# Attention pipeline: a second half-bank for the transposed attention output, and a new order of per-tile work on TensorE, ScalarE and VectorE

A Trainium2 kernel in raw Bass, reviewed for correctness before it was run.

## The reference

~~~python
import numpy as np
import jax
import jax.numpy as jnp
def _softmax(x, axis=-1):
    return jax.nn.softmax(x, axis=axis)
def _gelu(x):
    return jax.nn.gelu(x, approximate=True)
def _silu(x):
    return jax.nn.silu(x)
def _sigmoid(x):
    return jax.nn.sigmoid(x)
def _layernorm(x, axis=-1, eps=1e-05):
    m = jnp.mean(x, axis=axis, keepdims=True)
    v = jnp.var(x, axis=axis, keepdims=True)
    return (x - m) / jnp.sqrt(v + eps)
def _scatter_add(tgt, idx, src, axis=0):
    return tgt.at[idx].add(src)
def _segment_sum(src, seg, n):
    return jax.ops.segment_sum(src, seg, n)
kernel_name = 'mk_flamingo_gated_d1_seqx_r4_559645'
def setup_inputs(seed: int=0):
    np.random.seed(seed)
    _w = jnp.asarray
    def _rec_inputs():
        import jax
        import jax.numpy as jnp
        _rk = jax.random.key(seed)
        x = -0.0002928 + 1 * jax.random.normal(jax.random.fold_in(_rk, 1), (2, 1024, 256), jnp.float32)
        _lenS = 1024 - jax.random.randint(jax.random.fold_in(_rk, 7), (2,), 0, max(1, 1024 // 4) + 1, jnp.int32)
        _lenS2 = 77 - jax.random.randint(jax.random.fold_in(_rk, 8), (2,), 0, max(1, 77 // 4) + 1, jnp.int32)
        _ctx_1024P = jax.random.normal(jax.random.fold_in(_rk, 11), (2, 16, 256), jnp.float32)
        _ctx_1024c = jax.random.dirichlet(jax.random.fold_in(_rk, 511), 0.3 * jnp.ones((16,), jnp.float32), (2, 77))
        _ctx_1024t = jnp.einsum('bsk,bkd->bsd', _ctx_1024c, _ctx_1024P)
        _ctx_1024t = _ctx_1024t * jax.lax.rsqrt(jnp.mean(jnp.square(_ctx_1024t)) + 1e-12) * 0.953939
        ctx_1024 = -1.39393e-06 + 0.999914 * (_ctx_1024t + 0.3 * jax.random.normal(jax.random.fold_in(_rk, 611), (2, 77, 256), jnp.float32))
        _validS = jnp.arange(1024)[None, :] < _lenS[:, None]
        _validS2 = jnp.arange(77)[None, :] < _lenS2[:, None]
        _causal = jnp.tril(jnp.ones((1024, 1024), dtype=bool))
        mask_BxS2_bf0 = jnp.logical_not(jnp.ones((2, 77), dtype=bool))
        _g = jax.random.normal(jax.random.fold_in(_rk, 9001), (2, 1), jnp.float32)
        _g = jnp.sign(_g) * jnp.maximum(jnp.abs(_g), 1.0) + (_g == 0) * 1.0
        g_xattn = _g[0]
        g_ffn = _g[1]
        return (x, ctx_1024, mask_BxS2_bf0, g_xattn, g_ffn)
    x, ctx_1024, mask_BxS2_bf0, g_xattn, g_ffn = _rec_inputs()
    def _L0_xattn_setup():
        import jax, jax.numpy as jnp
        import numpy as np
        D_MODEL = 256
        N_HEADS = 16
        SEQ = 512
        BATCH = 2
        key = jax.random.key(seed)
        ks = jax.random.split(key, 12)
        s = 1.0 / np.sqrt(D_MODEL)
        return {'q_input': jax.random.normal(ks[0], (BATCH, SEQ, D_MODEL), jnp.float32), 'k_input': jax.random.normal(ks[1], (BATCH, SEQ, D_MODEL), jnp.float32), 'v_input': jax.random.normal(ks[2], (BATCH, SEQ, D_MODEL), jnp.float32), 'key_padding_mask': jnp.zeros((BATCH, SEQ), dtype=bool), 'wq': jax.random.normal(ks[3], (D_MODEL, D_MODEL), jnp.float32) * s, 'bq': jnp.zeros((D_MODEL,), jnp.float32), 'wk': jax.random.normal(ks[4], (D_MODEL, D_MODEL), jnp.float32) * s, 'bk': jnp.zeros((D_MODEL,), jnp.float32), 'wv': jax.random.normal(ks[5], (D_MODEL, D_MODEL), jnp.float32) * s, 'bv': jnp.zeros((D_MODEL,), jnp.float32), 'wo': jax.random.normal(ks[6], (D_MODEL, D_MODEL), jnp.float32) * s, 'bo': jnp.zeros((D_MODEL,), jnp.float32)}
    _L0_xattn_all = _L0_xattn_setup()
    _L0_xattn_in = {k: v for k, v in _L0_xattn_all.items() if k in ('wq', 'bq', 'wk', 'bk', 'wv', 'bv', 'wo', 'bo')}
    del _L0_xattn_all
    def _L0_ffn_setup():
        import jax, jax.numpy as jnp
        import numpy as np
        B, S, D, F, E = (4, 512, 256, 1024, 8)
        LN_EPS = 1e-05
        key = jax.random.key(seed)
        ks = jax.random.split(key, 6)
        sc = 0.02
        return {'x': jax.random.normal(ks[0], (B, S, D), dtype=jnp.float32), 'Wr': jax.random.normal(ks[1], (D, E), dtype=jnp.float32) * sc, 'br': jnp.zeros((E,), jnp.float32), 'ln_g': jnp.ones((D,), jnp.float32), 'ln_b': jnp.zeros((D,), jnp.float32), 'W1': jax.random.normal(ks[2], (E, D, F), dtype=jnp.float32) * sc, 'b1': jnp.zeros((E, F), jnp.float32), 'W2': jax.random.normal(ks[3], (E, F, D), dtype=jnp.float32) * sc, 'b2': jnp.zeros((E, D), jnp.float32)}
    _L0_ffn_all = _L0_ffn_setup()
    _L0_ffn_in = {k: v for k, v in _L0_ffn_all.items() if k in ('Wr', 'br', 'ln_g', 'ln_b', 'W1', 'b1', 'W2', 'b2')}
    del _L0_ffn_all
    return {'x': x, 'ctx_1024': ctx_1024, 'mask_BxS2_bf0': mask_BxS2_bf0, 'g_xattn': g_xattn, 'g_ffn': g_ffn, 'L0_xattn_wq': _L0_xattn_in['wq'], 'L0_xattn_bq': _L0_xattn_in['bq'], 'L0_xattn_wk': _L0_xattn_in['wk'], 'L0_xattn_bk': _L0_xattn_in['bk'], 'L0_xattn_wv': _L0_xattn_in['wv'], 'L0_xattn_bv': _L0_xattn_in['bv'], 'L0_xattn_wo': _L0_xattn_in['wo'], 'L0_xattn_bo': _L0_xattn_in['bo'], 'L0_ffn_Wr': _L0_ffn_in['Wr'], 'L0_ffn_br': _L0_ffn_in['br'], 'L0_ffn_ln_g': _L0_ffn_in['ln_g'], 'L0_ffn_ln_b': _L0_ffn_in['ln_b'], 'L0_ffn_W1': _L0_ffn_in['W1'], 'L0_ffn_b1': _L0_ffn_in['b1'], 'L0_ffn_W2': _L0_ffn_in['W2'], 'L0_ffn_b2': _L0_ffn_in['b2']}
def reference(x, ctx_1024, mask_BxS2_bf0, g_xattn, g_ffn, L0_xattn_wq, L0_xattn_bq, L0_xattn_wk, L0_xattn_bk, L0_xattn_wv, L0_xattn_bv, L0_xattn_wo, L0_xattn_bo, L0_ffn_Wr, L0_ffn_br, L0_ffn_ln_g, L0_ffn_ln_b, L0_ffn_W1, L0_ffn_b1, L0_ffn_W2, L0_ffn_b2):
    import jax
    import jax.numpy as jnp
    def _L0_xattn_ref(q_input, k_input, v_input, key_padding_mask, wq, bq, wk, bk, wv, bv, wo, bo):
        import jax, jax.numpy as jnp
        import numpy as np
        D_MODEL = 256
        N_HEADS = 16
        SEQ = 512
        BATCH = 2
        B, Lq, _ = q_input.shape
        Lk = k_input.shape[1]
        d_head = D_MODEL // N_HEADS
        Q = q_input @ wq.T + bq
        K = k_input @ wk.T + bk
        V = v_input @ wv.T + bv
        Qh = Q.reshape(B, Lq, N_HEADS, d_head).transpose(0, 2, 1, 3)
        Kh = K.reshape(B, Lk, N_HEADS, d_head).transpose(0, 2, 1, 3)
        Vh = V.reshape(B, Lk, N_HEADS, d_head).transpose(0, 2, 1, 3)
        scores = jnp.einsum('bhqd,bhkd->bhqk', Qh, Kh) / jnp.sqrt(jnp.float32(d_head))
        causal = jnp.arange(Lk)[None, :] > jnp.arange(Lq)[:, None]
        scores = jnp.where(causal[None, None], -jnp.inf, scores)
        scores = jnp.where(key_padding_mask[:, None, None, :], -jnp.inf, scores)
        probs = jnp.where(jnp.all(jnp.isinf(scores)), jnp.full_like(scores, 1.0 / Lk), jax.nn.softmax(scores, axis=-1))
        out = jnp.einsum('bhqk,bhkd->bhqd', probs, Vh)
        out = out.transpose(0, 2, 1, 3).reshape(B, Lq, D_MODEL)
        return out @ wo.T + bo
    def _L0_ffn_ref(x, Wr, br, ln_g, ln_b, W1, b1, W2, b2):
        import jax, jax.numpy as jnp
        import numpy as np
        B, S, D, F, E = (4, 512, 256, 1024, 8)
        LN_EPS = 1e-05
        tokens_shape = x.shape[:-1]
        xt = x.reshape(-1, x.shape[-1])
        router_logits = xt @ Wr + br
        router_probs = jax.nn.softmax(router_logits, axis=-1)
        gates = jnp.max(router_probs, axis=-1, keepdims=True)
        idx = jnp.argmax(router_probs, axis=-1)
        onehot = jax.nn.one_hot(idx, E, dtype=xt.dtype)
        mu = jnp.mean(xt, axis=-1, keepdims=True)
        var = jnp.mean(jnp.square(xt - mu), axis=-1, keepdims=True)
        xn = (xt - mu) * jax.lax.rsqrt(var + LN_EPS) * ln_g + ln_b
        h = jnp.einsum('te,td,edf->tf', onehot, xn, W1) + b1[idx]
        h = jax.nn.relu(h)
        y = jnp.einsum('te,tf,efd->td', onehot, h, W2) + b2[idx]
        y = y * gates
        return y.reshape(tokens_shape + (y.shape[-1],))
    x = x + jnp.tanh(g_xattn[0]) * _L0_xattn_ref(_layernorm(x, axis=-1), ctx_1024, ctx_1024, mask_BxS2_bf0, L0_xattn_wq, L0_xattn_bq, L0_xattn_wk, L0_xattn_bk, L0_xattn_wv, L0_xattn_bv, L0_xattn_wo, L0_xattn_bo)
    x = x + jnp.tanh(g_ffn[0]) * _L0_ffn_ref(_layernorm(x, axis=-1), L0_ffn_Wr, L0_ffn_br, L0_ffn_ln_g, L0_ffn_ln_b, L0_ffn_W1, L0_ffn_b1, L0_ffn_W2, L0_ffn_b2)
    return x
_drawn_inputs = setup_inputs
def setup_inputs(seed=0):
    import zlib
    import numpy as np
    out = dict(_drawn_inputs(seed))
    spreads = {'L0_xattn_bq': (0.0, 0.416),
     'L0_xattn_bk': (0.0, 2.0),
     'L0_xattn_bv': (0.0, 0.1),
     'L0_xattn_bo': (0.0, 0.1),
     'L0_ffn_br': (0.0, 0.312),
     'L0_ffn_ln_g': (1.0, 0.6),
     'L0_ffn_ln_b': (0.0, 2.0),
     'L0_ffn_b1': (0.0, 0.8),
     'L0_ffn_b2': (0.0, 0.449)}
    factors = {}
    for name, (base, spread) in spreads.items():
        noise = np.random.default_rng([zlib.crc32(name.encode()), seed]).standard_normal(out[name].shape)
        drawn = base * np.exp(spread * noise) if base else spread * noise
        out[name] = jnp.asarray(drawn.astype(out[name].dtype))
    for name, factor in factors.items():
        out[name] = (out[name] * factor).astype(out[name].dtype)
    return out
~~~

## The kernel before

This version passed the check below.

Parts that the change does not touch are left out, as marked.

~~~python
from contextlib import ExitStack
import concourse.bass as bass
from concourse import mybir
F32 = mybir.dt.float32
F32R = mybir.dt.float32r
BF16 = mybir.dt.bfloat16
I32 = mybir.dt.int32
U8 = mybir.dt.uint8
ALU = mybir.AluOpType
ACT = mybir.ActivationFunctionType
AX = mybir.AxisListType
B, S, D = 2, 1024, 256
H, DH = 16, 16
LK = 77
E, F = 8, 1024
T = B * S
NT = T // 128
TPB = NT // B
NS = NT + E - 1
NC = 10
HK = H * LK
PW = 260
NEG = -1.0e30
EPS = 1e-5
WARM = (6, 2, 7, 14, 9, 11, 5)
ROUND = 1.5 * 2.0 ** 30
CONST_COLS = [
# ... lines 28 to 31 left out
CONST_AT = {}
# ... lines 33 to 36 left out
CONST_W = _at
# ... lines 38 to 45 left out
def flamingo(nc, x, ctx_in, mask, g_x, g_f, wq, bq, wk, bk, wv, bv, wo, bo,
             Wr, br, ln_g, ln_b, W1, b1, W2, b2, consts, sel, out):
    scratch = nc.dram_tensor("rows_dram", [T, PW], F32, kind="Internal").ap()
    x_rows = x.rearrange("b s d -> (b s) d")
    out_rows = out.rearrange("b s d -> (b s) d")
    with ExitStack() as ctx:
        tiles_only = ExitStack()
        def sb(name, shape, dt=F32, to=ctx):
            return to.enter_context(nc.sbuf_tensor(name, shape, dt))
        def sbt(name, shape, dt=F32):
            return sb(name, shape, dt, tiles_only)
        def sem(name):
            return ctx.enter_context(nc.semaphore(name))
# ... lines 59 to 82 left out
        VB = sbt("VB", [128, B, NC, 51])
# ... lines 84 to 93 left out
        XX = sbt("XX", [128, 4, 128])
        QT = sbt("QT", [128, 2, 128])
        mx = sbt("mx", [128, 2, H])
        Pb = sbt("Pb", [128, 2, NC * 128])
        PT = sbt("PT", [128, 2, NC, 128])
        rden = sbt("rden", [128, 2, H])
        On = sbt("On", [128, D])
        OT = sbt("OT", [128, 2, 128])
# ... lines 102 to 110 left out
        R = PTf.bitcast(BF16)[:, 0:3 * NT * 24].rearrange("p (i v s) -> p i v s", v=3, s=24)
# ... lines 112 to 126 left out
        KT = stage("W2", 2 * LK).rearrange("p (m k) -> p m k", m=2)
        CV = stage("W2", 2 * B * LK).rearrange("p (k b n) -> p k b n", k=2, b=B)
        vnat = stage("W2", B * H * 17, LK).rearrange("p (b h w) -> p b h w", b=B, w=17)
        brow = stage("W2", 128, 8)
        KI = stage("W2", B * LK).rearrange("p (b k) -> p b k", b=B)
# ... lines 132 to 138 left out
        pS = ctx.enter_context(nc.psum_tensor("pS", [128, 4, 512], F32))
        pT = ctx.enter_context(nc.psum_tensor("pT", [128, 2, 512], F32))
        pA = ctx.enter_context(nc.psum_tensor("pA", [128, 512], F32))
        pB = ctx.enter_context(nc.psum_tensor("pB", [128, 512], F32))
        LOADS = ["id", "ctx", "wk", "mr", "bq", "bk", "bv", "x0", "wq", "cst", "x1", "wv", "sel", "x2", "bm", "gx",
# ... lines 144 to 148 left out
        EVENTS = [
# ... lines 150 to 192 left out
        HALVES = ((0, NT // 2), (NT // 2, NT))
# ... lines 194 to 205 left out
        def pr_bank(i):
            return pS[:, 2, 0:256] if i == NT - 2 else pB[:, 0:256]
        def heads(m):
            return pS[:, 2 * m:2 * m + 2, 0:308].rearrange("p n (h k) -> p n h k", h=4)
# ... lines 210 to 213 left out
        NZ = len(zin)
# ... lines 215 to 227 left out
        def _(e):
# ... lines 229 to 249 left out
            load_x(2, 4)
            e.dma_start(selv, sel[0:LK, 0:NC * 128]).then_inc(d["sel"], 16)
            e.dma_start(bmask, sel[:, NC * 128:NC * 179]).then_inc(d["bm"], 16)
            e.dma_start(bob[:, :], bo.partition_broadcast(128)).then_inc(d["bo"], 16)
            e.dma_start(brb[:, :], br.partition_broadcast(128)).then_inc(d["br"], 16)
            e.dma_start(wrs[:, :, :], Wr.rearrange("(k p) e -> p k e", p=128)).then_inc(d["wr"], 16)
            for c in range(1, 4):
                load_x(4 * c, 4 * c + 4)
            e.dma_start(upper, sel[:, NC * 179:NC * 179 + 128]).then_inc(d["up"], 16)
            e.wait_ge(g["dve_bst"], 1)
            for r in (0, 64, 96):
# ... lines 261 to 266 left out
            e.wait_ge(g["act_b96"], 15)
            e.wait_ge(g["dve_VB"], 2)
            e.wait_ge(g["dve_bcol"], 1)
            e.wait_ge(g["dve_pois"], 4)
# ... lines 271 to 274 left out
            for x_ in range(5, 8):
                e.wait_ge(g["dve_x2"], 2 * x_ - 2)
                load_W1(x_)
                e.wait_ge(g["dve_x2"], 2 * x_ - 1)
                load_W2(x_)
        @block.gpsimd
        def _(e):
# ... lines 282 to 345 left out
            for n in range(NT):
# ... lines 347 to 362 left out
                if n == 3:
                    for m in range(2):
                        e.wait_ge(g["act_KT"], m + 1)
                        e.tensor_tensor(Kbd[:, 1, m, :].rearrange("p (j k) -> p j k", j=2),
                                        KT[:, m, :].unsqueeze(1).broadcast_to([128, 2, LK]), pairs,
                                        ALU.mult).then_inc(g["pool_Kbd"], 1)
                if n and n + 3 < NT:
                    rstd1(n + 3)
                if n + 2 < NT:
                    x_plus_bias(n + 2)
                if n % 4 == 0 and n >= 8:
                    store_rows(n // 4 - 2)
            y, z = NT - 2, NT - 1
# ... lines 376 to 420 left out
        def _(e):
            def copy_xT(i):
                e.wait_ge(g["pe_xT"], i + 1)
                if i:
                    e.wait_ge(g["pe_Q"], 2 * i)
                e.activation(XX[:, 0:2, :].rearrange("p k n -> p (k n)"), pA[:, 0:256], ACT.Copy).then_inc(
                    g["act_XX"], 1)
            def copy_x2T(i):
                e.wait_ge(g["pe_x2T"], i + 1)
                if i == NT - 1:
                    e.wait_ge(g["pe_lg"], i - 1)
                elif i < NT - 2 and i:
                    e.wait_ge(g["pe_lg"], i)
                e.activation(x2T_half(i).rearrange("p k n -> p (k n)"), x2T_bank(i), ACT.Copy).then_inc(
                    g["act_X2"], 1)
            def copy_wT(nth, n, bk_):
                e.wait_ge(g["pe_wT"], nth)
                e.activation(wT[n][:, :, :].rearrange("p k d -> p (k d)"), bank[bk_], ACT.Copy).then_inc(
                    g["act_wT"], 1)
            def query(i):
                for m in range(2):
                    e.wait_ge(g["pe_Q"], 2 * i + m + 1)
                    if i:
                        e.wait_ge(g["pe_S"], i)
                    e.activation(QT[:, m, :], (pA, bank["T0"])[m][:, 0:128], ACT.Identity,
                                 bias=bqc[:, m:m + 1]).then_inc(g["act_Q"], 1)
            def exp(i, m):
                p2 = Pb[:, i % 2, 616 * m:616 * m + 616]
                e.wait_ge(g["dve_Sm"], 2 * i + m + 1)
                e.activation(p2, p2, ACT.Exp, scale=0.25).then_inc(g["act_P"], 1)
            def copy_PT(i, grp):
                bk_ = bank[("T1", "T0", "T1")[grp]]
                e.wait_ge(g["pe_PT"], 3 * i + grp + 1)
                if i >= 2:
                    e.wait_ge(g["pe_PV"], i - 1)
                if grp < 2:
                    e.activation(PT[:, i % 2, 4 * grp:4 * grp + 4, :].rearrange("p c n -> p (c n)"), bk_,
                                 ACT.Copy).then_inc(g["act_PT"], 1)
                else:
                    e.activation(PT[:, i % 2, 8, :], bk_[:, 0:128], ACT.Copy)
                    e.activation(PT[0:80, i % 2, 9, :], bk_[0:80, 128:256], ACT.Copy).then_inc(g["act_PT"], 1)
            def copy_OT(i):
                e.wait_ge(g["pe_OT"], i + 1)
                if i:
                    e.wait_ge(g["pe_pr"], i)
                e.activation(OT[:, :, :].rearrange("p k n -> p (k n)"), pA[:, 0:256],
                             ACT.Copy).then_inc(g["act_OT"], 1)
            def gate_exp(j):
                e.wait_ge(g["dve_L0"], j + 1)
                e.activation(Lb[:, j % 2, 2, :, :], Lb[:, j % 2, 0, :, :], ACT.Exp).then_inc(g["act_ge"], 1)
            def bias_high(step, c):
                r = b96_rows[step]
                if step:
                    e.wait_ge(g["dve_b96"], nth_left[step - 1, c])
                e.activation(b96[r, D * c:D * c + D], bst[r, D * c:D * c + D], ACT.Copy).then_inc(g["act_b96"], 1)
            e.dma_start(ident, consts[:, 0:128]).then_inc(d["id"], 16)
            e.dma_start(wr4["wq"], wq.rearrange("(k p) d -> p k d", p=128)).then_inc(d["wq"], 16)
            e.wait_ge(g["pe_ctxT"], 1)
            e.activation(ctxT, pctx, ACT.Copy).then_inc(g["act_ctxT"], 1)
            copy_wT(1, "wk", "T0")
            copy_wT(2, "wq", "T1")
            copy_xT(0)
            e.wait_ge(g["dve_bcol"], 1)
            query(0)
            e.wait_ge(g["dve_Kbd"], 1)
            e.activation(KT[:, 0, :], pS[:, 0, LK:2 * LK], ACT.Identity, bias=bkc[:, 0:1]).then_inc(g["act_KT"], 1)
            e.wait_ge(g["dve_Kbd"], 2)
            e.activation(KT[:, 1, :], pS[:, 3, LK:2 * LK], ACT.Identity, bias=bkc[:, 1:2]).then_inc(g["act_KT"], 1)
            copy_wT(3, "wv", "T1")
            e.wait_ge(d["gx"], 16)
            e.wait_ge(d["gf"], 16)
            e.activation(tg[:, :], gx[:, :], ACT.Tanh).then_inc(g["act_tg"], 1)
            copy_xT(1)
            e.wait_ge(g["pe_wT"], 4)
            e.wait_ge(g["act_tg"], 1)
            e.activation(wT["wo"][:, :, :].rearrange("p k d -> p (k d)"), bank["T0"], ACT.Copy,
                         scale=tg[:, 0:1]).then_inc(g["act_wT"], 1)
            for n in range(NT):
                if n:
                    copy_PT(n - 1, 0)
                if n >= 2:
                    copy_OT(n - 2)
                if n:
                    copy_PT(n - 1, 1)
                exp(n, 0)
                if n and n + 1 < NT:
                    copy_xT(n + 1)
                if n:
                    copy_PT(n - 1, 2)
                else:
                    query(1)
                exp(n, 1)
                for step in (0, 2, 4):
                    c = n - 1 - step
                    if 0 <= c < 5:
                        if step == 0 and c == 0:
                            e.wait_ge(d["bst"], 96)
                        bias_high(step, c)
                if n and n + 1 < NT:
                    query(n + 1)
                if n >= 2:
                    copy_x2T(n - 2)
                if n % 4 == 3 and n >= 7:
                    gate_exp(n // 4 - 1)
            y, z = NT - 2, NT - 1
            copy_PT(z, 0)
            copy_PT(z, 1)
            copy_OT(y)
            copy_PT(z, 2)
            copy_OT(z)
            copy_x2T(y)
            copy_x2T(z)
            gate_exp(3)
            for hf in range(2):
                e.wait_ge(g["dve_ohs"], hf + 1)
                i0, i1 = HALVES[hf]
                e.activation(R[:, i0:i1, 0, :], ohs_half[hf], ACT.Copy, scale=cv("pcol")).then_inc(g["act_R0"], 1)
            r_of = {}
            def regs(s):
                r_of[s] = (e.value_load(slot_e[0:1, s:s + 1], min_val=0, max_val=E - 1),
                           e.value_load(slot_new[0:1, s:s + 1], min_val=0, max_val=1) if s else None)
            def W1_copy(s, k, n):
                e.activation(W1c[k][n][:, :], W1s[:, bass.ds(r_of[s][0] * 2048 + 1024 * k + 512 * n, 512)],
                             ACT.Copy).then_inc(g["act_W1"], 1)
            def W2_high(s, c):
                if s:
                    e.wait_ge(g["pe_y"], 2 * (s - 1) + c // 2 + 1)
                e.activation(W2p[0][c][:, :], W2s[:, bass.ds(r_of[s][0] * 2048 + 512 * c, 512)],
                             ACT.Copy).then_inc(g["act_W2h"], 1)
            def layer_in(s):
# ... lines 551 to 553 left out
                for k in range(2):
                    e.activation(znf[s % 2][:, 128 * k:128 * k + 128], pA[:, 128 * k:128 * k + 128], ACT.Identity,
                                 scale=lgc[:, k:k + 1], bias=lbc[:, k:k + 1]).then_inc(g["act_zn"], 1)
            def relu(s):
# ... lines 558 to 564 left out
            def high(s, n):
                if n == 0:
                    e.wait_ge(g["act_h"], 4 * s + 4)
                else:
                    e.wait_ge(g["dve_h"], 4 * s + 4)
                if s >= 2:
# ... lines 571 to 623 left out
            def from_slot(s):
                with e.If(used > s):
                    slot(s)
                    if s + 1 < NS:
                        from_slot(s + 1)
                    else:
                        e.wait_ge(osem[s % 2], 16 * (s // 2 + 1))
                        e.wait_ge(osem[(s - 1) % 2], 16 * ((s - 1) // 2 + 1))
# ... lines 632 to 641 left out
        def _(e):
# ... lines 643 to 666 left out
            def key_blocks(m):
                e.wait_ge(g["pe_K"], m + 1)
                e.scalar_tensor_tensor(out=Kbd[:, 0, m, :].rearrange("p (j k) -> p j k", j=2),
                                       in0=pS[:, 3 * m, 0:LK].unsqueeze(1).broadcast_to([128, 2, LK]),
                                       scalar=bkc[:, m:m + 1], in1=pairs, op0=ALU.add,
                                       op1=ALU.mult).then_inc(g["dve_Kbd"], 1)
            def smax(i, m):
                e.wait_ge(g["pe_S"], i + 1)
                e.tensor_reduce(mx[:, i % 2, 8 * m:8 * m + 8].rearrange("p (n h) -> p n h", n=2), heads(m), AX.X,
                                ALU.max).then_inc(g["dve_own"], 1)
                return own.up()
            def ssub(i, m, t_max):
                if i >= 2:
                    e.wait_ge(g["pe_PT"], 3 * (i - 2) + 3)
                e.wait_ge(g["dve_own"], t_max)
                e.tensor_tensor(
                    Pb[:, i % 2, 616 * m:616 * m + 616].rearrange("p (n h k) -> p n h k", n=2, h=4), heads(m),
                    mx[:, i % 2, 8 * m:8 * m + 8].rearrange("p (n h) -> p n h", n=2).unsqueeze(3).broadcast_to(
                        [128, 2, 4, LK]), ALU.subtract).then_inc(g["dve_Sm"], 1)
            def norm(i):
                o3 = pB[:, 0:272].rearrange("p (h w) -> p h w", h=H)
                r = rden[:, i % 2, :]
                e.wait_ge(g["pe_PV"], i + 1)
                e.tensor_scalar(r.unsqueeze(2), o3[:, :, 16:17], 1e-30, None, ALU.max).then_inc(g["dve_own"], 1)
                e.wait_ge(g["dve_own"], own.up())
                e.reciprocal(r, r).then_inc(g["dve_own"], 1)
                if i:
                    e.wait_ge(g["pe_OT"], i)
                e.wait_ge(g["dve_own"], own.up())
                e.tensor_tensor(On[:, :].rearrange("p (h d) -> p h d", h=H), o3[:, :, 0:16],
                                r.unsqueeze(2).broadcast_to([128, H, 16]), ALU.mult).then_inc(g["dve_On"], 1)
            def resid(i):
                e.wait_ge(g["pe_pr"], i + 1)
                e.wait_ge(g["pool_xb"], i + 1)
                e.tensor_tensor(xs[:, i, 0:D], pr_bank(i), xs[:, i, 0:D], ALU.add).then_inc(g["dve_x2"], 1)
            def stats2(i, other=iter(())):
                j = i % 4
                e.wait_ge(g["dve_x2"], i + 1)
                e.bn_stats(st2[:, j, 0:6], xs[:, i, 0:D]).then_inc(g["dve_own"], 1)
                t = own.up()
# ... lines 707 to 717 left out
            def router(j):
                L, C = (Lb[:, j % 2, n, :, :] for n in (0, 1))
# ... lines 720 to 769 left out
            def value_blocks():
                for grp, bk_ in ((1, "T1"), (0, "B")):
# ... lines 772 to 774 left out
                    e.tensor_tensor(
                        VB[:, :, 5 * grp:5 * grp + 5, :],
                        bank[bk_][:, 0:510].rearrange("p (c b w) -> p b c w", c=5, b=B),
                        bmask.rearrange("p (c w) -> p c w", c=NC)[:, 5 * grp:5 * grp + 5, :].unsqueeze(1).broadcast_to(
                            [128, B, 5, 51]), ALU.mult).then_inc(g["dve_VB"], 1)
            def poison():
                for b in range(B):
                    seen = scr[:, 0:LK]
                    if b:
                        e.wait_ge(g["dve_own"], t)
                    else:
                        e.wait_ge(g["dve_bias0"], 1)
                    e.scalar_tensor_tensor(out=seen, in0=cv("causal"), scalar=1.0, in1=valid[:, b, :],
# ... lines 788 to 807 left out
                for b in range(B):
                    for first in range(2):
                        lo, hi = (TPB * b, TPB * b + 1) if first else (TPB * b + 1, TPB * b + TPB)
                        c = 2 * b + 1 - first
                        e.tensor_scalar(pois[:, lo:hi], cz[:, c:c + 1].broadcast_to([128, hi - lo]), 0.0, None,
# ... lines 813 to 890 left out
            e.wait_ge(g["dve_own"], t_oma)
            mask_bias(0)
            stats1(1)
            e.wait_ge(g["dve_bcol"], 1)
            key_blocks(0)
            key_blocks(1)
            normed1(1)
            t_max = {}
            def step(part):
                next(part, None)
            nothing = iter(())
            poisoned = poison()
            for n in range(NT):
                j = n // 4 - 1
                route = router(j) if n % 4 == 3 and j >= 0 else nothing
                gates = gate(j - 1) if n % 4 == 0 and j >= 1 else nothing
                t_max[0] = smax(n, 0)
                ssub(n, 0, t_max[0])
                step(gates)
                if n == 1:
                    value_blocks()
                if n >= 2:
                    resid(n - 2)
                t_max[1] = smax(n, 1)
                if n == 3:
                    e.wait_ge(d["br"], 16)
                step(gates)
                if 2 <= n <= 6:
                    step(poisoned)
                ssub(n, 1, t_max[1])
                step(route)
                if 2 <= n <= 6:
                    step(poisoned)
                if n >= 2:
                    stats2(n - 2, route)
                if n == 0:
                    e.wait_ge(g["pe_V"], 1)
                    e.wait_ge(g["pool_V"], 2)
                    stats1(2)
                    for b in range(B):
                        e.tensor_scalar(
                            vnat[:, b, :, 0:16], pB[0:LK, 256 * b:256 * b + 256].rearrange("p (h d) -> p h d", h=H),
                            vcol[0:LK, b:b + 1], None, ALU.mult).then_inc(g["dve_V"], 1)
                if n == 6:
                    for _ in poisoned:
# ... lines 936 to 940 left out
                if n + 3 < NT:
                    stats1(n + 3, route)
                if n + 2 < NT:
                    normed1(n + 2)
                for _ in route:
                    pass
                for stp in (1, 3):
# ... lines 948 to 950 left out
                if n == 2:
                    e.wait_ge(g["pe_PV"], n)
                    centre_router()
                if n % 4 == 2 and n >= 6:
                    e.wait_ge(g["pe_PV"], n)
                    logits(n // 4 - 1)
                if n:
# ... lines 958 to 1046 left out
            def regs(s):
                r_of[s] = (e.value_load(slot_e[0:1, s:s + 1], min_val=0, max_val=E - 1),
                           e.value_load(slot_new[0:1, s:s + 1], min_val=0, max_val=1) if s else None)
            def W1_copy(s, k, n):
                e.tensor_copy(W1c[k][n][:, :],
# ... lines 1052 to 1139 left out
        def _(e):
# ... lines 1141 to 1147 left out
            def weight(n, bk_):
                e.wait_ge(d[n], 16)
                for k in range(2):
                    o = bank[bk_][:, 256 * k:256 * k + 256]
                    by_head = o.rearrange("p (m r x) -> p r m x", m=2, r=4)
                    for m in range(2):
                        t = transpose(by_head[:, 2 * m:2 * m + 2, :, :] if n in ("wq", "wk")
                                      else o[:, 128 * m:128 * m + 128], wr4[n][:, m, 128 * k:128 * k + 128])
                t.then_inc(g["pe_wT"], 1)
            def transpose_x(i):
                e.wait_ge(g["dve_xh"], i + 1)
                transpose(pA[:, 0:128], xh[:, i % 2, 0:128])
                transpose(pA[:, 128:256], xh[:, i % 2, 128:256]).then_inc(g["pe_xT"], 1)
            def transpose_x2(i):
                o = x2T_bank(i)
                e.wait_ge(g["dve_x2"], i + 1)
                if i == NT - 2:
                    e.wait_ge(g["act_PT"], 3 * NT)
                elif i == NT - 1:
                    e.wait_ge(g["act_X2"], i)
                elif i + 2 < NT:
                    e.wait_ge(g["act_PT"], 3 * (i + 1) + 2)
                transpose(o[:, 0:128], xs[:, i, 0:128])
                transpose(o[:, 128:256], xs[:, i, 128:256]).then_inc(g["pe_x2T"], 1)
            def query(i):
                e.wait_ge(g["act_XX"], i + 1)
                for m in range(2):
                    o = (pA, bank["T0"])[m][:, 0:128]
                    if m == 1 and i == 1:
                        e.wait_ge(g["act_wT"], 4)
                    if m == 1 and i >= 3:
                        transpose_x2(i - 3)
                    for k in range(2):
# ... lines 1181 to 1183 left out
            def scores(i):
                b, first = i // TPB, i % TPB == 0
                e.wait_ge(g["act_Q"], 2 * i + 2)
                if i:
                    e.wait_ge(g["dve_Sm"], 2 * i)
                if first:
                    if b:
                        e.wait_ge(g["pool_Kbd"], 2)
                    else:
                        e.wait_ge(g["pool_id"], 1)
                        e.wait_ge(g["act_KT"], 2)
                    e.wait_ge(g["dve_bias0"], b + 1)
                for m in range(2):
                    for r in range(4):
                        rows = slice(32 * r, 32 * r + 32)
                        t = e.matmul(pS[:, r, 154 * m:154 * m + 154], QT[rows, m, :], Kbd[rows, b, m, :],
                                     start=(m == 0), stop=(m == 1 and not first), skip_group_check=True)
                if first:
                    for r in range(4):
# ... lines 1203 to 1206 left out
            def transpose_P(i, grp):
                bk_ = ("T1", "T0", "T1")[grp]
                chunks = range(4 * grp, min(4 * grp + 4, NC))
                if grp == 0:
                    e.wait_ge(g["act_P"], 2 * i + 1)
                    if i:
                        e.wait_ge(g["act_PT"], 3 * i)
                    else:
                        e.wait_ge(g["act_wT"], 3)
                elif grp == 1:
                    e.wait_ge(g["act_P"], 2 * i + 2)
                    if i >= 2:
                        e.wait_ge(g["act_X2"], i - 1)
                else:
                    e.wait_ge(g["act_PT"], 3 * i + 1)
                    if i == 0:
                        e.wait_ge(g["dve_VB"], 1)
                for c in chunks:
                    n = chunk_rows(c)
                    t = transpose(bank[bk_][0:n, 128 * (c - 4 * grp):128 * (c - 4 * grp) + 128],
                                  Pb[:, i % 2, 128 * c:128 * c + n])
                t.then_inc(g["pe_PT"], 1)
            def attend(i):
                b = i // TPB
                if i == 0:
                    e.wait_ge(g["dve_VB"], 2)
                for c in range(NC):
                    n = chunk_rows(c)
                    h0 = chunk_head(c)
                    if c % 4 == 0:
                        e.wait_ge(g["act_PT"], 3 * i + c // 4 + 1)
                    if c == 0 and i:
                        e.wait_ge(g["dve_x2"], min(i, NT - 2))
                    t = e.matmul(pB[:, 17 * h0:17 * h0 + 51], PT[0:n, i % 2, c, :], VB[0:n, b, c, :], start=(c == 0),
                                 stop=(c == NC - 1), skip_group_check=True)
                t.then_inc(g["pe_PV"], 1)
            def transpose_O(i):
                e.wait_ge(g["dve_On"], i + 1)
                if i < NT - 2:
                    e.wait_ge(g["act_Q"], 2 * (i + 2) + 1)
                transpose(pA[:, 0:128], On[:, 0:128])
                transpose(pA[:, 128:256], On[:, 128:256]).then_inc(g["pe_OT"], 1)
            def project(i):
                e.wait_ge(g["act_OT"], i + 1)
                if i == 0:
                    e.wait_ge(g["act_wT"], 4)
                if i != NT - 2:
                    e.wait_ge(g["dve_On"], i + 1)
                for k in range(2):
                    t = e.matmul(pr_bank(i), OT[:, k, :], wT["wo"][:, k, :], start=(k == 0), stop=(k == 1))
                t.then_inc(g["pe_pr"], 1)
            def sum_router():
                e.wait_ge(d["wr"], 16)
                e.wait_ge(g["dve_ones32"], 1)
                e.wait_ge(g["dve_x2"], 1)
                for k in range(2):
                    t = e.matmul(pB[:, 288:288 + E], ones32, wrs[:, k, :], start=(k == 0), stop=(k == 1))
                t.then_inc(g["pe_wr"], 1)
            def route(i):
                e.wait_ge(g["act_X2"], i + 1)
                if i == 0:
                    e.wait_ge(g["dve_wr"], 2)
                if i < NT - 3:
                    e.wait_ge(g["dve_x2"], i + 2)
                elif i == NT - 3:
                    e.wait_ge(g["dve_On"], NT)
                if i % 4 == 0 and i:
                    e.wait_ge(g["dve_lg"], i // 4)
                for k in range(2):
                    t = e.matmul(logit_bank(i)[:, i % 4, :], x2T_half(i)[:, k, :], wrs[:, k, :], start=(k == 0),
                                 stop=(k == 1), skip_group_check=True)
                t.then_inc(g["pe_lg"], 1)
            def ranks(grp):
                lo, hi = groups[grp]
                if grp == 0:
                    e.wait_ge(g["dve_Sm"], 2 * NT)
                e.wait_ge(g["dve_oh"], hi // 4)
                t = e.matmul(ranked(grp), upperb[:, :], oh[:, lo:hi, :], start=(grp == 0), stop=False,
                             skip_group_check=True)
                for n in range(1, hi - lo):
                    t = e.matmul(ranked(grp)[:, n:hi - lo, :], onesb[:, :], oh[:, lo:hi - n, :], start=False,
                                 stop=(n == hi - lo - 1), skip_group_check=True)
                t.then_inc(g["pe_rank"], 1)
            def counts(grp):
                e.wait_ge(g["dve_oh"], groups[grp][1] // 4)
                for i in range(*groups[grp]):
                    e.matmul(cnt, onesb[:, :], oh[:, i, :], start=(i == 0), stop=(i == NT - 1), skip_group_check=True)
                    for later in range(grp + 1, len(groups)):
                        n = groups[later][1] - groups[later][0]
                        e.matmul(ranked(later), onesb[:, :], oh[:, i, :].unsqueeze(1).broadcast_to([128, n, E]),
                                 start=(i == 0 and later == 1), stop=False, skip_group_check=True)
            def value_rows():
                e.wait_ge(d["sel"], 16)
# ... lines 1300 to 1313 left out
            for b in range(B):
                for k in range(2):
                    t = transpose(pA[:, 160 * k + LK * b:160 * k + LK * b + LK], ctxs[0:LK, b, 128 * k:128 * k + 128])
            t.then_inc(g["pe_ctxT"], 1)
            e.wait_ge(g["dve_ones32"], 1)
# ... lines 1319 to 1327 left out
                             start=True, stop=True, skip_group_check=True)
            t.then_inc(g["pe_vcol"], 1)
            warm(1, pS[:, 3, :])
            e.wait_ge(g["dve_CV"], 1)
            transpose_x(0)
            warm(1, pS[:, 3, :])
            for n in ("bq", "bk", "lng", "lnb"):
                e.wait_ge(d[n], 16)
            transpose(pS[:, 2, 0:8], brow).then_inc(g["pe_bq"], 1)
            warm(1, pS[:, 3, :])
            e.wait_ge(g["act_wT"], 2)
            query(0)
            e.wait_ge(g["dve_ck"], 4)
            for m in range(2):
                for k in range(2):
                    t = e.matmul(pS[:, 3 * m, 0:B * LK], wT["wk"][:, k, 128 * m:128 * m + 128],
                                 CV[:, k, :, :].rearrange("p b n -> p (b n)"), start=(k == 0), stop=(k == 1))
                t.then_inc(g["pe_K"], 1)
            weight("wv", "T1")
            for n in range(NT):
                scores(n)
                if n >= 2:
                    transpose_O(n - 2)
                if n == 0:
                    e.wait_ge(g["act_Q"], 1)
                    transpose_x(1)
                    weight("wo", "T0")
                    e.wait_ge(g["act_wT"], 3)
                    e.wait_ge(g["dve_vcol"], 1)
                    e.wait_ge(d["bv"], 16)
                    for b in range(B):
                        o = pB[0:LK, 256 * b:256 * b + 256]
                        for k in range(2):
                            e.matmul(o, ctxT[:, k, LK * b:LK * b + LK], wT["wv"][:, k, :], start=(k == 0), stop=False)
                        t = e.matmul(o, ones32[0:1, 0:LK], bvr, start=False, stop=True)
                    t.then_inc(g["pe_V"], 1)
                if n == 1:
                    value_rows()
                if n:
                    transpose_P(n - 1, 1)
                    if n >= 2:
                        project(n - 2)
                    if n == 1:
                        e.wait_ge(g["act_Q"], 2 * n + 1)
                    if n + 1 < NT:
                        transpose_x(n + 1)
                    transpose_P(n - 1, 2)
                    if n == 2:
                        sum_router()
                    if n >= 3:
                        route(n - 3)
                    attend(n - 1)
                if n + 1 < NT:
                    query(n + 1)
                if n == NT - 1:
                    transpose_x2(n - 2)
                transpose_P(n, 0)
            y, z = NT - 2, NT - 1
            transpose_P(z, 1)
            e.wait_ge(g["pool_up"], 1)
            ranks(0)
            transpose_O(y)
            transpose_P(z, 2)
            attend(z)
            project(y)
            transpose_O(z)
            route(y - 1)
            transpose_x2(y)
            project(z)
            counts(0)
            transpose_x2(z)
            route(y)
            route(z)
            warm(WARM[2], pS[:, 2, :])
            counts(1)
            ranks(1)
            warm(WARM[3], pS[:, 2, :])
            for hf in range(2):
                e.wait_ge(g["dve_ohr"], NT)
                e.wait_ge(g["dve_lg"], 4)
                e.wait_ge(g["act_R0"], hf + 1)
                e.wait_ge(g["dve_R1"], hf + 1)
                for i in range(*HALVES[hf]):
                    t = e.matmul(ids, ohr[:, i, :], R[:, i, :, :], start=(i == 0), stop=(i == NT - 1))
            t.then_inc(g["pe_ids"], 1)
            warm(WARM[4], pS[:, 2, :])
            def transpose_z(s):
                e.wait_ge(g["dve_z"], s + 1)
                e.wait_ge(g["act_zn"], 2 * s) if s else e.wait_ge(g["act_OT"], NT)
                transpose(pA[:, 0:128], zn[s % 2][:, 0:128])
                transpose(pA[:, 128:256], zn[s % 2][:, 128:256]).then_inc(g["pe_zT"], 1)
            def hidden(s, n):
                e.wait_ge(g["act_zn"], 2 * s + 2)
                e.wait_ge(g["act_W1"], 2 + s if n else 1 if s == 0 else 1 + s)
                e.wait_ge(g["dve_W1"], (n + 1) if s == 0 else 3 * s + 1 + n)
                if s >= 2:
                    if n:
                        e.wait_ge(g["dve_h"], 4 * (s - 2) + 4)
                    else:
                        e.wait_ge(g["act_h"], 4 * (s - 2) + 4)
                for c in range(4):
# ... lines 1429 to 1433 left out
            def output(s):
# ... lines 1435 to 1438 left out
                for grp in range(2):
                    for parts in (((0, 0), (0, 1)), ((1, 0),)):
                        for c in range(4 * grp, 4 * grp + 4):
                            for a, b_ in parts:
                                if c == 4 * grp and (a, b_) == (0, 0):
                                    e.wait_ge(g["act_hT"], 2 * s + grp + 1)
                                    e.wait_ge(g["pool_W2l"] if grp else g["dve_W2l"], 2 * s + 1)
                                elif c == 4 * grp + 2 and (a, b_) == (0, 0):
                                    e.wait_ge(g["pool_W2l"] if grp else g["dve_W2l"], 2 * s + 2)
                                elif c == 4 * grp and a == 1:
                                    e.wait_ge(g["dve_hT"], 2 * s + grp + 1)
                                t = e.matmul(o, hT[s % 2][a][:, 128 * c:128 * c + 128],
                                             W2p[b_][c // 2][:, D * (c % 2):D * (c % 2) + D], start=False,
                                             stop=(c == 7 and a == 1))
                    t.then_inc(g["pe_y"], 1)
            e.wait_ge(g["dve_ohe"], 1)
# ... lines 1455 to 1482 left out
def constants():
# ... lines 1484 to 1490 left out
    put("pair", (p[:, None] % 32 // 16) == np.arange(2)[None, :])
    bm = np.zeros((128, NC, 3, 17))
    sel = np.zeros((128, NC * 179 + 128), np.float32)
    for ch in range(NC):
        for r in range(128):
            row = 128 * ch + r
            if row < HK:
                bm[r, ch, row // LK - chunk_head(ch), :] = 1
                sel[row % LK, row] = 1
    sel[:, NC * 128:NC * 179] = bm.reshape(128, -1)
    sel[:, NC * 179:] = p[:, None] < p[None, :]
    put("causal", np.arange(LK)[None, :] > p[:, None])
    put("e8", np.arange(8)[None, :] / 8)
# ... lines 1504 to 1511 left out
_INS = ["x", "ctx_1024", "mask_BxS2_bf0", "g_xattn", "g_ffn", "L0_xattn_wq", "L0_xattn_bq", "L0_xattn_wk",
        "L0_xattn_bk", "L0_xattn_wv", "L0_xattn_bv", "L0_xattn_wo", "L0_xattn_bo", "L0_ffn_Wr", "L0_ffn_br",
        "L0_ffn_ln_g", "L0_ffn_ln_b", "L0_ffn_W1", "L0_ffn_b1", "L0_ffn_W2", "L0_ffn_b2"]
def kernel(**inputs):
# ... lines 1516 to 1523 left out
    for name, a in named:
        arrays[f"in_{name}_dram"] = a
        args.append(nc.dram_tensor(f"in_{name}_dram", a.shape, _mybir.dt.from_np(a.dtype), kind="ExternalInput").ap())
    args.append(nc.dram_tensor("out_0_dram", (B, S, D), F32, kind="ExternalOutput").ap())
# ... lines 1528 to 1531 left out
~~~

## The change

The change shortens the per-tile critical path of the attention phase. The transposed attention output moves to `pA[:, 256:512]`, so that `transpose_x(n + 1)` and `transpose_O(n - 2)` can both be issued right after `scores(n)`. `query(n + 1)` moves ahead of the value matmuls, and `attend` is split in two around `transpose_P(n, 0)` so TensorE has work while ScalarE computes the exponentials. ScalarE's copies follow the same order, with `copy_PT(n, 0)` pulled into trip n. VectorE takes the second row maximum before the residual, and router waits move from `dve_x2` to `dve_On`.

~~~diff
--- before.py
+++ after.py
@@ -462,9 +462,9 @@
             def copy_OT(i):
                 e.wait_ge(g["pe_OT"], i + 1)
                 if i:
                     e.wait_ge(g["pe_pr"], i)
-                e.activation(OT[:, :, :].rearrange("p k n -> p (k n)"), pA[:, 0:256],
+                e.activation(OT[:, :, :].rearrange("p k n -> p (k n)"), pA[:, 256:512],
                              ACT.Copy).then_inc(g["act_OT"], 1)
             def gate_exp(j):
                 e.wait_ge(g["dve_L0"], j + 1)
                 e.activation(Lb[:, j % 2, 2, :, :], Lb[:, j % 2, 0, :, :], ACT.Exp).then_inc(g["act_ge"], 1)
@@ -495,36 +495,32 @@
             e.wait_ge(g["act_tg"], 1)
             e.activation(wT["wo"][:, :, :].rearrange("p k d -> p (k d)"), bank["T0"], ACT.Copy,
                          scale=tg[:, 0:1]).then_inc(g["act_wT"], 1)
             for n in range(NT):
-                if n:
-                    copy_PT(n - 1, 0)
                 if n >= 2:
                     copy_OT(n - 2)
+                if n and n + 1 < NT:
+                    copy_xT(n + 1)
                 if n:
                     copy_PT(n - 1, 1)
                 exp(n, 0)
-                if n and n + 1 < NT:
-                    copy_xT(n + 1)
                 if n:
                     copy_PT(n - 1, 2)
-                else:
-                    query(1)
+                if n + 1 < NT:
+                    query(n + 1)
+                if n >= 2:
+                    copy_x2T(n - 2)
                 exp(n, 1)
+                if n % 4 == 3 and n >= 7:
+                    gate_exp(n // 4 - 1)
                 for step in (0, 2, 4):
                     c = n - 1 - step
                     if 0 <= c < 5:
                         if step == 0 and c == 0:
                             e.wait_ge(d["bst"], 96)
                         bias_high(step, c)
-                if n and n + 1 < NT:
-                    query(n + 1)
-                if n >= 2:
-                    copy_x2T(n - 2)
-                if n % 4 == 3 and n >= 7:
-                    gate_exp(n // 4 - 1)
+                copy_PT(n, 0)
             y, z = NT - 2, NT - 1
-            copy_PT(z, 0)
             copy_PT(z, 1)
             copy_OT(y)
             copy_PT(z, 2)
             copy_OT(z)
@@ -908,11 +904,11 @@
                 ssub(n, 0, t_max[0])
                 step(gates)
                 if n == 1:
                     value_blocks()
+                t_max[1] = smax(n, 1)
                 if n >= 2:
                     resid(n - 2)
-                t_max[1] = smax(n, 1)
                 if n == 3:
                     e.wait_ge(d["br"], 16)
                 step(gates)
                 if 2 <= n <= 6:
@@ -1225,28 +1221,29 @@
                     n = chunk_rows(c)
                     t = transpose(bank[bk_][0:n, 128 * (c - 4 * grp):128 * (c - 4 * grp) + 128],
                                   Pb[:, i % 2, 128 * c:128 * c + n])
                 t.then_inc(g["pe_PT"], 1)
-            def attend(i):
+            def attend(i, chunks):
                 b = i // TPB
-                if i == 0:
-                    e.wait_ge(g["dve_VB"], 2)
-                for c in range(NC):
+                for c in chunks:
                     n = chunk_rows(c)
                     h0 = chunk_head(c)
                     if c % 4 == 0:
                         e.wait_ge(g["act_PT"], 3 * i + c // 4 + 1)
-                    if c == 0 and i:
+                    if c == 0 and i == 0:
+                        e.wait_ge(g["dve_VB"], 2)
+                    elif c == 0:
                         e.wait_ge(g["dve_x2"], min(i, NT - 2))
                     t = e.matmul(pB[:, 17 * h0:17 * h0 + 51], PT[0:n, i % 2, c, :], VB[0:n, b, c, :], start=(c == 0),
                                  stop=(c == NC - 1), skip_group_check=True)
-                t.then_inc(g["pe_PV"], 1)
+                if c == NC - 1:
+                    t.then_inc(g["pe_PV"], 1)
             def transpose_O(i):
                 e.wait_ge(g["dve_On"], i + 1)
                 if i < NT - 2:
                     e.wait_ge(g["act_Q"], 2 * (i + 2) + 1)
-                transpose(pA[:, 0:128], On[:, 0:128])
-                transpose(pA[:, 128:256], On[:, 128:256]).then_inc(g["pe_OT"], 1)
+                transpose(pA[:, 256:384], On[:, 0:128])
+                transpose(pA[:, 384:512], On[:, 128:256]).then_inc(g["pe_OT"], 1)
             def project(i):
                 e.wait_ge(g["act_OT"], i + 1)
                 if i == 0:
                     e.wait_ge(g["act_wT"], 4)
@@ -1257,20 +1254,18 @@
                 t.then_inc(g["pe_pr"], 1)
             def sum_router():
                 e.wait_ge(d["wr"], 16)
                 e.wait_ge(g["dve_ones32"], 1)
-                e.wait_ge(g["dve_x2"], 1)
+                e.wait_ge(g["dve_On"], 1)
                 for k in range(2):
                     t = e.matmul(pB[:, 288:288 + E], ones32, wrs[:, k, :], start=(k == 0), stop=(k == 1))
                 t.then_inc(g["pe_wr"], 1)
             def route(i):
                 e.wait_ge(g["act_X2"], i + 1)
                 if i == 0:
                     e.wait_ge(g["dve_wr"], 2)
-                if i < NT - 3:
-                    e.wait_ge(g["dve_x2"], i + 2)
-                elif i == NT - 3:
-                    e.wait_ge(g["dve_On"], NT)
+                if i < NT - 2:
+                    e.wait_ge(g["dve_On"], i + 2 if i < NT - 3 else NT)
                 if i % 4 == 0 and i:
                     e.wait_ge(g["dve_lg"], i // 4)
                 for k in range(2):
                     t = e.matmul(logit_bank(i)[:, i % 4, :], x2T_half(i)[:, k, :], wrs[:, k, :], start=(k == 0),
@@ -1345,13 +1340,19 @@
                 t.then_inc(g["pe_K"], 1)
             weight("wv", "T1")
             for n in range(NT):
                 scores(n)
+                if n == 0:
+                    e.wait_ge(g["act_Q"], 1)
+                if n + 1 < NT:
+                    transpose_x(n + 1)
                 if n >= 2:
                     transpose_O(n - 2)
+                if n == 2:
+                    sum_router()
+                if n >= 3:
+                    route(n - 3)
                 if n == 0:
-                    e.wait_ge(g["act_Q"], 1)
-                    transpose_x(1)
                     weight("wo", "T0")
                     e.wait_ge(g["act_wT"], 3)
                     e.wait_ge(g["dve_vcol"], 1)
                     e.wait_ge(d["bv"], 16)
@@ -1364,32 +1365,28 @@
                 if n == 1:
                     value_rows()
                 if n:
                     transpose_P(n - 1, 1)
-                    if n >= 2:
-                        project(n - 2)
-                    if n == 1:
-                        e.wait_ge(g["act_Q"], 2 * n + 1)
-                    if n + 1 < NT:
-                        transpose_x(n + 1)
+                if n >= 2:
+                    project(n - 2)
+                if n:
                     transpose_P(n - 1, 2)
-                    if n == 2:
-                        sum_router()
-                    if n >= 3:
-                        route(n - 3)
-                    attend(n - 1)
                 if n + 1 < NT:
                     query(n + 1)
-                if n == NT - 1:
+                else:
                     transpose_x2(n - 2)
+                if n:
+                    attend(n - 1, range(NC // 2))
                 transpose_P(n, 0)
+                if n:
+                    attend(n - 1, range(NC // 2, NC))
             y, z = NT - 2, NT - 1
             transpose_P(z, 1)
             e.wait_ge(g["pool_up"], 1)
             ranks(0)
             transpose_O(y)
             transpose_P(z, 2)
-            attend(z)
+            attend(z, range(NC))
             project(y)
             transpose_O(z)
             route(y - 1)
             transpose_x2(y)
~~~

## The check

The check is the build for the chip, then a run in the instruction-level simulator with its race detector on. The run must end, and the outputs must be finite and agree with the reference within bounds. The ways it can end:

A. it passes
B. a data race: two accesses to the same memory (SBUF, PSUM or DRAM) that nothing orders, a PSUM bank conflict among them
C. a semaphore race: a wait that different increments can meet, or an increment or clear that is not ordered with a wait and can change what the wait sees
D. deadlock or hang: instructions wait on each other for ever, whether the build finds the cycle, the simulator stops, or the run times out
E. NaN or inf turns up in an output or on the way
F. wrong values: finite, but they differ from the reference by more than the check allows
G. a read of memory that was never written or still holds another tile's data, or an access out of bounds
H. the build refuses the kernel: no space, an operand or instruction that the hardware rules do not allow, or a check of the builder such as low-precision accumulation
I. the chip stops the program with an error

## The review, before the run

**pA, now shared by x and O transposes.** TensorE writes `pA[:, 0:256]`, then `pA[:, 256:512]`, back to back. ScalarE runs `copy_OT(n - 2)` first, and its wait on `pe_OT` covers both writes for n >= 2. The next TensorE write is `query(n + 1)` with m = 0, behind `act_OT` (in `project`) and `act_XX >= n + 2`. `transpose_x(n + 2)` follows `scores(n + 1)`, whose `act_Q` wait of 2(n+1)+2 covers ScalarE's read of `pA[:, 0:128]`. That also replaces the deleted n == 1 wait. The tail is ordered by `act_OT`. Safe.

**pB.** `route(n - 3)` and `sum_router` now precede `project(n - 2)`. The last VectorE read of pB is `norm(n - 2)`, which comes after `resid(n - 3)`, and `dve_On >= n - 1` covers both. `attend(n - 1)` still waits for `dve_x2 >= n - 1`. No other matmul touches pB between its halves, so the accumulation bits survive. `pe_PV` is still incremented once per tile, at c = 9. Safe.

**T1.** `transpose_P(n, 0)` waits for `act_PT >= 3n`, and group 2 waits for 3i+1. The `act_PT` sequence remains (0,0), (0,1), (0,2), (1,0) and so on, so the counts keep their meaning. Safe.

**Deadlock.** ScalarE in trip n needs `transpose_O(n - 2)`, which needs `norm(n - 2)` and `attend(n - 2)` from trip n-1. `copy_PT(n, 0)` needs `transpose_P(n, 0)`, which needs `exp(n, 0)` and `copy_PT(n - 1, 2)`, both earlier on ScalarE. `gate_exp` waits on the router work of the same VectorE trip, whose visible code needs nothing later from ScalarE. `resid` after `smax(n, 1)` still gets `project(n - 2)`. No cycle found.

**SBUF reuse.** XX is guarded by `pe_Q` and `pe_lg`, QT by `pe_S`, PT by `pe_PV`, On by `pe_OT` and Pb by `pe_PT`. All hold after the move.

**T0: the least trustworthy place.** Five things share this bank: P group 1 (all 512 columns), `query` with m = 1 (columns 0:128), x2T, and the early wk and wo transposes. Before the change, `query(n + 1)` came after the whole of `attend(n - 1)`. That waits for `act_PT` up to 3(n-1)+3, so `copy_PT(n - 1, 1)` had finished reading T0. Now `query(n + 1)` comes before `attend`, and the guard must come from inside `query`:

- i = 1: `e.wait_ge(g["act_wT"], 4)` covers the wo copy.
- i >= 3: `transpose_x2(i - 3)` waits for `act_PT >= 3(i - 2) + 2`, which is exactly `copy_PT(i - 2, 1)`.
- i = 2: neither branch applies.

Trip n = 1 on TensorE runs `transpose_P(0, 1)` into T0, `transpose_P(0, 2)` into T1, then `query(2)`. The waits after the T0 write are `act_PT >= 1` (only `copy_PT(0, 0)`), `dve_VB >= 1` and `act_XX >= 3`.

On ScalarE, trip 1 is `copy_xT(2)`, then `copy_PT(0, 1)`. The increment that brings `act_XX` to 3 comes before the T0 read, so it proves nothing about it. `dve_VB` comes from `value_blocks`, which in the visible code depends on scores and value rows, not on `copy_PT(0, 1)`. The omitted `value_rows` runs before `transpose_P(0, 1)`, so it cannot wait for that copy either. The three omitted lines in `query` have room only for the matmul and its increment.

So `query(2)` with m = 1 writes `bank["T0"][:, 0:128]` while ScalarE's read of all of T0 has no ordering against it. Only two narrow transposes and two matmuls separate the end of `transpose_P(0, 1)` from that write, against a 512-column PSUM copy. If they overlap, chunk 4 of tile 0's P can be corrupted. The Trainium skill (PSUM — Partial Sum Buffer) also lists a TensorE write against a ScalarE read in one bank and quadrant as a collision error. A wait for `act_PT >= 2` at i = 2 would close it.

**Shapes, dtypes, numerics.** The new slices stay within 512 fp32 columns, and the arithmetic is unchanged.

Chances: A 0.09, B 0.82, C 0.01, D 0.03, E 0.005, F 0.03, G 0.005, H 0.005, I 0.005.

Forecast: B

## The result

The version failed with a data race.

~~~text
PsumBankConflict: PSUM bank conflict (core 0): Activation READ(pT) and the earlier PE WRITE(pT) both use PSUM bank 4, partitions 0-31, and nothing orders them: the earlier instruction is PE instruction #103 and engine Activation is only synchronized with PE instructions through #97. Two engines may not access one 2048-byte PSUM bank within the same 32-partition quadrant at the same time, reads included and whether or not their bytes overlap (here partitions 0-127 on PE and 0-127 on Activation): the bank is one single-ported RAM per partition and the hardware does not arbitrate. On trn2 the NEFF runs to completion and NRT reports TRAINIUM_NC_ERROR_TYPE_PSUM_COLLISION (NRT_EXEC_COMPLETED_WITH_ERR, code 1004), a colliding read can return corrupted data and a colliding Activation or DVE write is mostly dropped; measured for every pairing of a PE write, an Activation read or write and a DVE read or write in one block, clean across quadrants and across banks. Order the two with a semaphore wait, or put them on different banks. (neuron-cc's scheduler fences such pairs, in a pass concourse does not run; Tile serializes the accesses to each PSUM bank.)
Prior Instruction I-6999 :  PE Matmult out=[dt.float32@pT_set:[[1024, 128], [1, 128]]] in=[dt.float32@XX_set+128:[[512, 128], [1, 128]], dt.float32@wqT_set+384:[[512, 128], [1, 128]]] start_tensor_calc=False stop_tensor_calc=True tile_size=(128, 128) tile_position=(0, 0)  update:S[pe_Q]++1
Current Instruction I-1670 : ACT Activation wait:S[pe_PT]>=2 out=[dt.float32@PT_set+512:[[2560, 128], [1, 512]]] in=[dt.float32@pT_set:[[1024, 128], [1, 512]], 0, 1, 0] func=ActivationFunctionType.Copy  update:S[act_PT]++1
~~~

## The repair

A later version passed the same check. Against the failing version:

~~~diff
--- before.py
+++ after.py
@@ -1165,18 +1165,20 @@
                     e.wait_ge(g["act_PT"], 3 * (i + 1) + 2)
                 transpose(o[:, 0:128], xs[:, i, 0:128])
                 transpose(o[:, 128:256], xs[:, i, 128:256]).then_inc(g["pe_x2T"], 1)
             def query(i):
                 e.wait_ge(g["act_XX"], i + 1)
                 for m in range(2):
                     o = (pA, bank["T0"])[m][:, 0:128]
                     if m == 1 and i == 1:
                         e.wait_ge(g["act_wT"], 4)
+                    if m == 1 and i >= 2:
+                        e.wait_ge(g["act_PT"], 3 * (i - 2) + 2)
                     if m == 1 and i >= 3:
                         transpose_x2(i - 3)
                     for k in range(2):
                         t = e.matmul(o, wT["wq"][:, k, 128 * m:128 * m + 128], XX[:, k, :], start=(k == 0),
                                      stop=(k == 1))
                     t.then_inc(g["pe_Q"], 1)
             def scores(i):
                 b, first = i // TPB, i % TPB == 0
                 e.wait_ge(g["act_Q"], 2 * i + 2)
~~~

## Why

**The fault.** Bank T0 holds P group 1 until `copy_PT(i, 1)` has read it. `query` with m = 1 also writes columns 0:128 of that bank: `o = (pA, bank["T0"])[m][:, 0:128]`. In TensorE's trip n the change moved `query(n + 1)` in front of `attend(n - 1)`. The old place supplied an order that `query` itself does not always state.

**The old order, n = 1.** `attend(0)` waited at c = 0, 4 and 8 for `act_PT` of 1, 2 and 3, through `e.wait_ge(g["act_PT"], 3 * i + c // 4 + 1)`. `copy_PT(0, 1)` makes the second increment, so `query(2)`, issued after `attend(0)`, was ordered behind it.

**The new order, n = 1.** TensorE issues `transpose_P(0, 1)` into T0, `transpose_P(0, 2)` into T1, then `query(2)`. The waits that remain are `act_PT >= 1` in `transpose_P(0, 2)`, which is only `copy_PT(0, 0)`, then `dve_VB >= 1`, then `act_XX >= 3`. ScalarE's trip 1 runs `copy_xT(2)`, which makes that third `act_XX`, before `copy_PT(0, 1)`. None of these waits shows that the T0 read is done.

Inside `query`, `i == 1` has the `act_wT` wait. For `i >= 3`, `transpose_x2(i - 3)` waits for `act_PT >= 3 * (i - 2) + 2`. At i = 2 neither applies.

**The message.** The current instruction waits for `S[pe_PT]>=2`, reads all 512 columns of `pT` from offset 0 and writes `PT_set+512`. That is `copy_PT(0, 1)`: 3·0 + 1 + 1 = 2, and chunk 4 starts at 4·128 = 512. The prior one reads `XX_set+128` and `wqT_set+384` and raises `pe_Q`. That is `query` with k = 1 and m = 1, since 256 + 128 = 384.

The numbers fit `query(2)`. ScalarE's wait covers PE through #97, the last transpose of group 1. Two transposes of chunks 8 and 9 and four query matmuls then end at #103, if only these instructions are counted. `query(1)` is issued in trip 0, before `transpose_P(0, 1)`, and is therefore ordered by the `pe_PT` wait.

**The repair.** Two lines were added:

- `if m == 1 and i >= 2:`
- `e.wait_ge(g["act_PT"], 3 * (i - 2) + 2)`

At i = 2 the threshold is 2, which is the increment attached to `copy_PT(0, 1)`. The write now follows the end of the read, so this is a cure rather than a silenced check. The version with it passed.

From i = 3 on, the new wait asks for the same value that `transpose_x2(i - 3)` asks for next. It adds no order there; it only makes the guard explicit in `query`. Limiting it to i = 2 should be enough (not run). The diff has no unrelated lines.

**What is not settled.** The message calls the write earlier and says nothing orders the two. It does not say whether the two instructions overlapped in simulated time, nor whether the output would have exceeded its bounds. Part of `value_blocks` is left out, but the missing order was confirmed by the tool.

## On a chip

Yes, it could do harm. The Trainium skill (PSUM — Partial Sum Buffer) reports that a TensorE write meeting a ScalarE read in one bank and quadrant raises a collision error and mostly spoils the read; without overlap, the code shows that a write landing first puts query values in chunk 4 of tile 0's transposed probabilities. Whether the timing on a chip produces either one was not run.

## The review in hindsight

The forecast was right, and so were the instruction pair and the trip. The deciding step was to ask what `attend` had supplied before the move and then to look for that guard in `query`, case by case: "i = 2: neither branch applies." It also closed the tempting substitute, `act_XX >= 3`, by noting that ScalarE makes that increment before the T0 read. The wait it proposed, `act_PT >= 2` at i = 2, is what the repair amounts to there.

One small flaw is in the harm described: "If they overlap, chunk 4 of tile 0's P can be corrupted." Overlap is not required. The message names the query write as the earlier access, and a write that finishes before the copy starts also replaces columns 0:128, with no collision at all.

## What to carry to other kernels

When a block of work moves earlier on one engine, list the waits inside the blocks it jumps over, because they may have been ordering it without being written for it. Then find for each shared PSUM bank a guard that still holds, and check every branch by index: here i = 1 had its own wait in `query`, i >= 3 was covered by a wait inside `transpose_x2`, and i = 2 was bare. An increment that the reading engine makes before a read, as with the third `act_XX` here, proves nothing about that read.
